# A change to a kernel

A Trainium2 kernel in Tile for eight cores. Each change is traced through the code before it is run; then its result is given, and at the end why.

## The inputs

From the reference program:

~~~python
kernel_name = 'mk_decoder_preln_d1_seqx_r4_80fc40'
~~~

The reference program's inputs, by name, type and shape, before any split over the cores:

~~~text
x: bfloat16 [8, 256, 512]
ctx_512: bfloat16 [8, 256, 128]
L0_attn_Wq: bfloat16 [512, 512]
L0_attn_Wkv: bfloat16 [512, 256]
L0_attn_Wo: bfloat16 [512, 512]
L0_attn_bo: bfloat16 [512]
L0_ffn_gate_w: bfloat16 [32, 512]
L0_ffn_gate_bias: bfloat16 [32]
L0_ffn_w1: bfloat16 [32, 512, 256]
L0_ffn_w2: bfloat16 [32, 256, 512]
L0_ffn_w3: bfloat16 [32, 512, 256]
L0_ffn_shared_gate: bfloat16 [512, 512]
L0_ffn_shared_up: bfloat16 [512, 512]
L0_ffn_shared_down: bfloat16 [512, 512]
~~~

## The kernel

This version passes the check below. Lines that stand in the diff are not repeated here, as marked.

~~~python
import ml_dtypes
import numpy as np
import concourse.bass as bass
from concourse import mybir
F32 = mybir.dt.float32
F16 = mybir.dt.float16
BF = mybir.dt.bfloat16
I32 = mybir.dt.int32
AF = mybir.ActivationFunctionType
ALU = mybir.AluOpType
AX = mybir.AxisListType
ET = mybir.EngineType
ALL8 = [list(range(8))]
MESH = ("core_a", "core_b", "hbm")
EPS = 1e-5
WARM = 40
def input_shard_spec():
    return {
        "x": (MESH, None, None),
        "ctx_512": (MESH, None, None),
        "L0_ffn_w1": (MESH, None, None),
        "L0_ffn_w2": (MESH, None, None),
        "L0_ffn_w3": (MESH, None, None),
    }
def _alibi_table():
    slopes = (2.0 ** -0.5) ** np.arange(1, 17)
    p = np.arange(128)
    keys = [128 + p, np.where(p < 64, 192 + p, p), 64 + p]
    t = np.zeros((128, 2, 2, 2, 2, 3, 64), np.float32)
    for s in range(3):
        q = 64 * (s + 1) + np.arange(64)
        d = np.abs(keys[s][:, None] - q[None, :])
        for h in range(16):
            g, j = h // 4, h % 4
            v = np.where(d > 64, np.exp(-slopes[h] * (d - 65.0)), 0.0)
            t[:, g // 2, j // 2, j % 2, g % 2, s, :] = v
    return t.reshape(128, -1).astype(np.float16)
def _const16():
# ... lines 39 to 46 stand in the diff
    rsel[:64] = (p[:64, None] % 16) == (p[None, :] % 16)
    bdiag = np.zeros((128, 32))
    bdiag[:64] = (p[:64, None] // 16) == (np.arange(32)[None, :] // 8)
    dsel = (p[:, None] // 16) == np.arange(8)[None, :]
    parts = [ident, tri, iota256, tok, iota16, iota8, rsel, bdiag, dsel]
    offs, o = [], 0
    for a in parts:
        offs.append((o, o + a.shape[1]))
        o += a.shape[1]
    return np.concatenate(parts, 1).astype(np.float16), offs
def kernel(tc, ins, outs):
    nc = tc.nc
    out = outs[0]
    c16_np, offs = _const16()
    c16_d = nc.inline_tensor(c16_np, name="c16_tab")
    ali_d = nc.inline_tensor(_alibi_table(), name="alibi_tab")
# ... lines 63 to 70 stand in the diff
        def S(shape, dt, name, pool=sb, **kw):
            return pool.tile(shape, dt, name=name, **kw)
        def P1(dt=F32, shape=None):
            ncnt[0] += 1
            return ps.tile(shape or [128, 512], dt, name=f"s1_{ncnt[0]}", tag="s1", bufs=4)
        def P2(dt=F32, shape=None):
            ncnt[0] += 1
            return ps.tile(shape or [128, 2, 512], dt, name=f"s2_{ncnt[0]}", tag="s2", bufs=2)
        mm = nc.tensor.matmul
        V, A, G = nc.vector, nc.scalar, nc.gpsimd
        x_sb = S([128, 2, 512], BF, "x_sb")
# ... lines 82 to 99 stand in the diff
        nc.sync.dma_start(out=bo[:], in_=ins["L0_attn_bo"][:].unsqueeze(0))
        gw = S([32, 512], BF, "gw")
        nc.sync.dma_start(out=gw[:], in_=ins["L0_ffn_gate_w"][:, :])
        gb16 = S([128, 32], BF, "gb16")
        nc.sync.dma_start(out=gb16[:], in_=ins["L0_ffn_gate_bias"][:].partition_broadcast(128))
        pid = nc.sync.partition_id()
        toff = S([128, 1], F32, "toff")
        nc.sync.dma_start(out=toff[:], in_=off_d[bass.ds(pid, 1), :].squeeze(0).partition_broadcast(128))
        wsg = S([128, 4, 512], BF, "wsg")
        wsu = S([128, 4, 512], BF, "wsu")
        wsd = S([128, 4, 512], BF, "wsd")
        for t, k in ((wsg, "L0_ffn_shared_gate"), (wsu, "L0_ffn_shared_up"), (wsd, "L0_ffn_shared_down")):
            nc.sync.dma_start(out=t[:], in_=ins[k][:, :].rearrange("(k p) n -> p k n", p=128))
        w13 = S([128, 2, 4, 4, 256], BF, "w13", tag="big")
        w1, w3 = w13[:, 0], w13[:, 1]
        w2 = S([128, 4, 2, 512], BF, "w2")
        nc.sync.dma_start(out=w1, in_=ins["L0_ffn_w1"][:, :, :].rearrange("e (k p) f -> p e k f", p=128))
        nc.sync.dma_start(out=w3, in_=ins["L0_ffn_w3"][:, :, :].rearrange("e (k p) f -> p e k f", p=128))
        nc.sync.dma_start(out=w2[:], in_=ins["L0_ffn_w2"][:, :, :].rearrange("e (k p) h -> p e k h", p=128))
        def cc(i):
            return c16[:, offs[i][0]:offs[i][1]]
        id16, tri, iota256, tokid, iota16, iota8, rsel, bdiag, dsel = [cc(i) for i in range(9)]
        idf = cf[:, 0:128]
        cte = cf[:, 128:160]
        one16 = S([128, 128], F16, "one16")
# ... lines 125 to 135 stand in the diff
            mm(wps[:, 0:128], lhsT=one16[:], rhs=one16[:], start=True, stop=True)
        xT = S([128, 4, 256], BF, "xT", tag="t2a")
        tp = P1(BF, [128, 4, 256])
# ... lines 139 to 177 stand in the diff
        cw = S([128, 2], F32, "cw")
# ... lines 179 to 235 stand in the diff
                (2, lo, 1, hi), (2, hi, 0, hi), (3, lo, 0, hi), (3, hi, 1, lo))):
            A.activation(out=va[dp, s, :, 0:32], in_=vps[sp, a, :].rearrange("p (g d) -> p g d", d=32), func=AF.Copy,
                         scale=r1[sp, a:a + 1])
        on = S([128, 2, 512], F16, "on", tag="t2b")
        rec1 = S([128, 2, 16], F32, "rec1")
        pts = {}
        for gp in range(2):
            for jp in range(2):
                t = P2()
                for jj in range(2):
                    j = 2 * jp + jj
                    rr = slice(32 * j, 32 * j + 32)
                    for gl in range(2):
                        g = 2 * gp + gl
                        for s in range(3):
                            c0 = (gl * 3 + s) * 64
                            mm(t[:, jj, c0:c0 + 64], lhsT=kT[rr, g, 64 * s:64 * s + 128], rhs=qT[rr, g, 64 * (s + 1):64 * (s + 2)],
                               start=True, stop=True)
                pe = S([128, 2, 2, 3, 64], F16, f"pe{gp}{jp}")
# ... lines 255 to 423 stand in the diff
        V.reciprocal(out=ws[:], in_=ws[:])
        wg16 = S([128, 2, 32], F16, "wg16")
        V.tensor_tensor(out=wg16[:], in0=wgt[:], in1=ws[:].unsqueeze(2).to_broadcast([128, 2, 32]), op=ALU.mult)
        aw = S([128, 8, 2, 32], F16, "aw")
# ... lines 428 to 433 stand in the diff
                for k in range(4):
                    mm(dst[:, f, :], lhsT=w[:, k, f * 128:(f + 1) * 128], rhs=hT[:, k, :], start=k == 0, stop=k == 3)
        th = S([128, 4, 256], F32, "th", tag="t4f")
        A.activation(out=th[:], in_=sg[:], func=AF.Tanh, scale=0.5)
        V.scalar_tensor_tensor(out=th[:], in0=th[:], scalar=1.0, in1=sg[:], op0=ALU.add, op1=ALU.mult)
        sT = S([128, 4, 256], BF, "sT", tag="t2d")
        V.scalar_tensor_tensor(out=sT[:], in0=th[:], scalar=0.5, in1=su[:], op0=ALU.mult, op1=ALU.mult)
        pidv = nc.vector.partition_id()
        mo = S([128, 16, 4], BF, "mo")
        V.tensor_copy(out=mo[:], in_=am[:].rearrange("p r a e -> p (r a) e")[:, :, bass.ds(pidv * 4, 4)])
        wo_ = S([128, 16, 4], F16, "wo_")
        V.tensor_copy(out=wo_[:], in_=aw[:].rearrange("p r a e -> p (r a) e")[:, :, bass.ds(pidv * 4, 4)])
        pe_ps = P1(F32, [128, 16, 4])
        mm(pe_ps[:], lhsT=tri, rhs=mo[:], start=True, stop=False)
        for c in range(15):
            mm(pe_ps[:, c + 1:16, :], lhsT=one16[:], rhs=mo[:, c:c + 1, :].to_broadcast([128, 15 - c, 4]),
               start=False, stop=c == 14)
        posi = S([128, 16, 4], I32, "posi")
        V.scalar_tensor_tensor(out=posi[:], in0=mo[:], scalar=-1024.0, in1=pe_ps[:], op0=ALU.mult, op1=ALU.add)
        plo, phi = S([128, 16, 4], I32, "plo"), S([128, 16, 4], I32, "phi")
        V.tensor_scalar(out=plo[:], in0=posi[:], scalar1=15, scalar2=None, op0=ALU.bitwise_and)
        V.tensor_scalar(out=phi[:], in0=posi[:], scalar1=4, scalar2=None, op0=ALU.arith_shift_right)
        oa = S([128, 16, 4, 16], F16, "oa", tag="t2e")
        obt = S([128, 16, 4, 8], F16, "obt")
        obv = S([128, 16, 2, 32], F16, "obv")
        V.tensor_tensor(out=oa[:], in0=plo[:].unsqueeze(3).to_broadcast([128, 16, 4, 16]),
                        in1=iota16.unsqueeze(1).unsqueeze(1).to_broadcast([128, 16, 4, 16]), op=ALU.is_equal)
        V.tensor_tensor(out=obt[:], in0=phi[:].unsqueeze(3).to_broadcast([128, 16, 4, 8]),
                        in1=iota8.unsqueeze(1).unsqueeze(1).to_broadcast([128, 16, 4, 8]), op=ALU.is_equal)
        V.tensor_tensor(out=obv[:, :, 0, :], in0=obt[:].rearrange("p c e j -> p c (e j)"),
                        in1=tokid.unsqueeze(2).to_broadcast([128, 16, 32]), op=ALU.mult)
        V.tensor_tensor(out=obv[:, :, 1, :].rearrange("p c (e j) -> p c e j", j=8), in0=obt[:],
                        in1=wo_[:].unsqueeze(3).to_broadcast([128, 16, 4, 8]), op=ALU.mult)
        ip = P1(F32, [128, 64])
        for c in range(16):
            mm(ip[0:64, :], lhsT=oa[:, c].rearrange("p e r -> p (e r)"), rhs=obv[:, c].rearrange("p t j -> p (t j)"),
               start=c == 0, stop=c == 15)
        im = S([64, 2, 32], F16, "im")
        V.tensor_tensor(out=im[:], in0=ip[0:64, :].rearrange("p (t j) -> p t j", t=2),
                        in1=bdiag[0:64, :].unsqueeze(1).to_broadcast([64, 2, 32]), op=ALU.mult)
        ip2 = P1(F32, [128, 8, 8])
        mm(ip2[:], lhsT=rsel[0:64, :], rhs=im[:].rearrange("p t j -> p (t j)"), start=True, stop=True)
        isel = S([128, 8, 8], F32, "isel")
        V.tensor_tensor(out=isel[:], in0=ip2[:], in1=dsel.unsqueeze(1).to_broadcast([128, 8, 8]), op=ALU.mult)
        isum = S([128, 8], F32, "isum")
        V.tensor_reduce(out=isum[:], in_=isel[:], axis=AX.X, op=ALU.add)
        gidx = S([128, 4], I32, "gidx")
# ... lines 481 to 487 stand in the diff
            ci.remote_dma_broadcast_einops(gall[:], isum[:, 0:4], remote_sem=ci.sems[0], repeat="R p e -> S p R e")
# ... lines 489 to 498 stand in the diff
                mm(acc[c][:], lhsT=sT[:, f, c * 128:(c + 1) * 128], rhs=wsd[:, f, :], start=f == 0, stop=False)
        oball = [S([128, 8, 512], BF, f"oball{e}") for e in range(4)]
        obm = [S([128, 512], BF, f"obm{e}") for e in range(4)]
        with tc.collective(replica_groups=ALL8, shared_outs=[t[:] for t in oball], sems=4, stream="o") as c3:
            for e in range(4):
                tp = P1(F16, [128, 4, 128])
                for k in range(4):
                    nc.tensor.transpose(tp[:, k, :], xg[e][:, k * 128:(k + 1) * 128], id16)
                xgT = S([128, 4, 128], F16, "xgT", wk)
                V.tensor_copy(out=xgT[:], in_=tp[:])
                hp = P2(F32, [128, 2, 2, 128])
                for i, w in enumerate((w1, w3)):
                    for f in range(2):
                        for k in range(4):
                            mm(hp[:, i, f, :], lhsT=w[:, e, k, f * 128:(f + 1) * 128], rhs=xgT[:, k, :], start=k == 0, stop=k == 3)
                tt = S([128, 2, 128], F32, "tt", wk)
                A.activation(out=tt[:], in_=hp[:, 0], func=AF.Tanh, scale=0.5)
                V.scalar_tensor_tensor(out=tt[:], in0=tt[:], scalar=1.0, in1=hp[:, 0], op0=ALU.add, op1=ALU.mult)
                hd = S([128, 2, 128], BF, "hd", wk)
                V.scalar_tensor_tensor(out=hd[:], in0=tt[:], scalar=0.5, in1=hp[:, 1], op0=ALU.mult, op1=ALU.mult)
                yp = P2()
                for f in range(2):
# ... lines 521 to 526 stand in the diff
            for c in range(2):
                for r in range(8):
                    mm(acc[c][:], lhsT=ohT[:, e, r, c * 128:(c + 1) * 128], rhs=oball[e][:, r, :], start=False, stop=e == 3 and r == 7)
        fo = S([128, 2, 512], BF, "fo")
        for c in range(2):
            V.tensor_tensor(out=fo[:, c, :], in0=acc[c][:], in1=x2[:, c, :], op=ALU.add)
        fall = S([128, 8, 2, 512], BF, "fall", tag="big")
        with tc.collective(replica_groups=ALL8, shared_outs=[fall[:]], sems=1, stream="f") as c4:
            c4.remote_dma_broadcast_einops(fall[:], fo[:], remote_sem=c4.sems[0], repeat="R p a f -> S p R a f")
            c4.wait_inc(c4.sems[0], 16, acquire=[fall[:]])
        for b in range(8):
            (nc.sync if b % 2 else nc.scalar).dma_start(out=out[b].rearrange("(a p) d -> p a d", p=128), in_=fall[:, b])
~~~

## The check

Each version is built for the chip and then run in the instruction-level simulator with its race detector on. The run must end, and the outputs must be finite and agree with the reference within bounds. A version can fail by a data race, a semaphore race, a deadlock, NaN or inf, wrong values, a read of memory that it has not written, or a refusal by the build. The simulator fills memory that was never written with NaN and refuses most reads of bytes that still belong to an earlier tile. Tile gives a tile its slot at its first write; tiles of one tag take their slots in the order in which the code first writes them, while other ready work may be reordered; a deadlock over slots is found when the kernel is built. The race detector takes semaphore waits and drains, with what follows from them, as order. Queue order serves between TensorE's matmuls and transposes, except in the row-tile case below; on another engine it does not order a compute instruction's write after an earlier compute instruction's read, whatever the distance. It also counts as data races, when nothing orders them, two engines on one PSUM bank and 32-partition quadrant, reads included; two matmuls from different row tiles of one tiling mode into one bank and quadrant; and two Pool instructions in which different Q7 cores both read or both write the same 16 partitions, the cores being counted from each operand's start partition. A wait on an engine's compute instruction covers its earlier compute instructions. Most reads of SBUF or PSUM bytes last written under another tensor's name are refused, padding included.

## Change 1, to the kernel above

~~~diff
--- before.py
+++ after.py
@@ -39,8 +39,9 @@
     p = np.arange(128)
     ident = np.eye(128)
     tri = (p[:, None] < p[None, :]).astype(np.float32)
-    iota256 = np.tile(np.arange(256)[None, :], (128, 1))
-    tok = p[:, None] + 128 * np.arange(16)[None, :] - 2047
+    iota256 = np.tile(np.concatenate([p, 1024 + p])[None, :], (128, 1))
+    c = np.arange(16)[None, :]
+    tok = p[:, None] + 128 * (c // 2) + 1024 * (c % 2) - 2047
     iota16 = np.tile(np.arange(16)[None, :], (128, 1))
     iota8 = np.tile(np.arange(8)[None, :] - 64, (128, 1))
     rsel = np.zeros((128, 128))
@@ -63,8 +64,9 @@
     cf_np = np.concatenate([np.eye(128), np.tile(1e-30 * np.arange(1, 33)[None, :], (128, 1))], 1).astype(np.float32)
     cf_d = nc.inline_tensor(cf_np, name="cf32_tab")
     idb_d = nc.inline_tensor(np.eye(128).astype(ml_dtypes.bfloat16), name="idb_tab")
-    off_d = nc.inline_tensor((2047.0 - 256.0 * np.arange(8)[:, None]).astype(np.float32), name="off_tab")
-    dx = nc.dram_tensor("x3_all", [8, 2, 128, 512], F16)
+    off_d = nc.inline_tensor((2047.0 - 128.0 * np.arange(8)[:, None]).astype(np.float32), name="off_tab")
+    dxa = nc.dram_tensor("x3_all", [2, 8, 128, 512], F16)
+    dx = [dxa[0], dxa[1]]
     with tc.sbuf_pool(name="sb", bufs=1) as sb, tc.sbuf_pool(name="wk", bufs=2) as wk, \
             tc.psum_pool(name="ps", bufs=1) as ps, tc.manual_schedule(engines={ET.PE}):
         ncnt = [0]
@@ -82,18 +84,18 @@
         nc.sync.dma_start(out=x_sb[:], in_=ins["x"][0].rearrange("(a p) d -> p a d", p=128))
         idb = S([128, 128], BF, "idb")
         nc.scalar.dma_start(out=idb[:], in_=idb_d[:])
+        wkv = S([128, 4, 256], BF, "wkv")
+        nc.sync.dma_start(out=wkv[:], in_=ins["L0_attn_Wkv"][:, :].rearrange("(k p) n -> p k n", p=128))
         wq = S([128, 4, 512], BF, "wq", tag="t4a")
         nc.sync.dma_start(out=wq[:], in_=ins["L0_attn_Wq"][:, :].rearrange("(k p) n -> p k n", p=128))
-        wkv = S([128, 4, 256], BF, "wkv")
-        nc.sync.dma_start(out=wkv[:], in_=ins["L0_attn_Wkv"][:, :].rearrange("(k p) n -> p k n", p=128))
+        cf = S([128, 160], F32, "cf")
+        nc.sync.dma_start(out=cf[:], in_=cf_d[:])
+        ali = S([128, 2, 2, 2, 2, 3, 64], F16, "ali")
+        nc.sync.dma_start(out=ali[:].rearrange("p a b c d e f -> p (a b c d e f)"), in_=ali_d[:])
         c16 = S([128, c16_np.shape[1]], F16, "c16")
         nc.sync.dma_start(out=c16[:], in_=c16_d[:])
-        cf = S([128, 160], F32, "cf")
-        nc.sync.dma_start(out=cf[:], in_=cf_d[:])
         ctx = S([128, 2, 128], BF, "ctx")
         nc.sync.dma_start(out=ctx[:], in_=ins["ctx_512"][0].rearrange("(a p) d -> p a d", p=128))
-        ali = S([128, 2, 2, 2, 2, 3, 64], F16, "ali")
-        nc.sync.dma_start(out=ali[:].rearrange("p a b c d e f -> p (a b c d e f)"), in_=ali_d[:])
         wo = S([128, 4, 512], BF, "wo", tag="t4f")
         nc.sync.dma_start(out=wo[:], in_=ins["L0_attn_Wo"][:, :].rearrange("(k p) n -> p k n", p=128))
         bo = S([1, 512], BF, "bo")
@@ -125,11 +127,17 @@
         V.memset(one16[:], 1.0)
         neghalf = S([128, 2], F32, "neghalf")
         V.memset(neghalf[:], -0.5)
-        def rstd_of(mv, name):
-            ve = S([128, 2], F32, name + "_ve")
-            V.tensor_scalar(out=ve[:], in0=mv[:, :, 1], scalar1=EPS, scalar2=None, op0=ALU.add)
-            r = S([128, 2], F32, name + "_r")
-            G.tensor_tensor(out=r[:], in0=ve[:], in1=neghalf[:], op=ALU.pow)
+        bm4 = S([128, 1], F32, "bm4")
+        V.memset(bm4[:], -4.0)
+        va = S([128, 4, 4, 33], F16, "va")
+        G.memset(va[:], 1.0)
+        vc = S([128, 2, 8, 17], BF, "vc")
+        G.memset(vc[:], 1.0)
+        def rstd_of(var, n, name):
+            ve = S([128, n], F32, name + "_ve")
+            V.tensor_scalar(out=ve[:], in0=var, scalar1=EPS, scalar2=None, op0=ALU.add)
+            r = S([128, n], F32, name + "_r")
+            G.tensor_tensor(out=r[:], in0=ve[:], in1=neghalf[:, 0:n], op=ALU.pow)
             return r
         wps = P1()
         for i in range(WARM):
@@ -139,39 +147,61 @@
         for k in range(4):
             for a in range(2):
                 nc.tensor.transpose(tp[:, k, a * 128:(a + 1) * 128], x_sb[:, a, k * 128:(k + 1) * 128], idb[:])
-        V.tensor_copy(out=xT[:, 0:2], in_=tp[:, 0:2])
-        A.copy(out=xT[:, 2:4], in_=tp[:, 2:4])
-        kTr = S([128, 8, 256], BF, "kTr")
-        ctxr = S([128, 2, 8, 8, 16], BF, "ctxr", tag="t4c")
-        for kc in range(2):
-            (V.tensor_copy if kc else A.copy)(
-                out=ctxr[:, kc], in_=ctx[:, kc].rearrange("p (g d) -> p g d", d=16).unsqueeze(2).to_broadcast([128, 8, 8, 16]))
-        for h in range(2):
-            tk = P1(BF, [128, 4, 256])
-            for gg in range(4):
-                g = 4 * h + gg
-                for kc in range(2):
-                    nc.tensor.transpose(
-                        tk[:, gg, kc * 128:(kc + 1) * 128],
-                        ctxr[:, kc, g].rearrange("p r d -> p (r d)"), idb[:])
-            (V.tensor_copy if h else A.copy)(out=kTr[:, 4 * h:4 * h + 4], in_=tk[:])
-        vc = S([128, 2, 8, 17], BF, "vc")
-        V.memset(vc[:], 1.0)
-        V.tensor_copy(out=vc[:, :, :, 0:16], in_=ctx[:].rearrange("p a (g d) -> p a g d", d=16))
+        A.copy(out=xT[:, 0:2], in_=tp[:, 0:2])
+        V.tensor_copy(out=xT[:, 2:4], in_=tp[:, 2:4])
         st1 = S([128, 2, 6], F32, "st1")
         mv1 = S([128, 2, 2], F32, "mv1")
         for a in range(2):
             V.bn_stats(out=st1[:, a, :], in_=x_sb[:, a, :])
         for a in range(2):
             V.bn_aggr(out=mv1[:, a, :], in_=st1[:, a, :])
-        r1 = rstd_of(mv1, "ln1")
+        r1 = rstd_of(mv1[:, :, 1], 2, "ln1")
         nmr = S([128, 2], F32, "nmr")
         V.scalar_tensor_tensor(out=nmr[:], in0=mv1[:, :, 0], scalar=-1.0, in1=r1[:], op0=ALU.mult, op1=ALU.mult)
+        wkr = S([128, 4, 4, 4, 32], BF, "wkr", tag="t4b")
+        V.tensor_copy(out=wkr[:], in_=wkv[:, :, 0:128].rearrange("p k (g d) -> p k g d", d=32).unsqueeze(3).to_broadcast([128, 4, 4, 4, 32]))
         sab = S([128, 2], F32, "sab")
         for a in range(2):
             junk = S([128, 512], BF, "junk", wk)
             A.activation(out=junk[:], in_=x_sb[:, a, :], func=AF.Abs, scale=r1[:, a:a + 1], bias=nmr[:, a:a + 1],
                          accum_out=sab[:, a:a + 1])
+        mps = P1()
+        for k in range(4):
+            mm(mps[0:1, 0:256], lhsT=one16[:, 0:1], rhs=xT[:, k, :], start=k == 0, stop=k == 3)
+        mrow = S([1, 256], F16, "mrow")
+        V.tensor_scalar(out=mrow[:], in0=mps[0:1, 0:256], scalar1=-1.0 / 512, scalar2=None, op0=ALU.mult)
+        cskv = S([1, 256], F16, "cskv")
+        cps = P1()
+        for k in range(4):
+            mm(cps[0:1, 0:256], lhsT=one16[:, 0:1], rhs=wkv[:, k, :], start=k == 0, stop=k == 3)
+        V.tensor_copy(out=cskv[:], in_=cps[0:1, 0:256])
+        ckr = S([1, 4, 4, 32], F16, "ckr")
+        V.tensor_copy(out=ckr[:], in_=cskv[:, 0:128].rearrange("p (g d) -> p g d", d=32).unsqueeze(2).to_broadcast([1, 4, 4, 32]))
+        kps = P2(F32, [128, 4, 256])
+        LV = slice(64, 256)
+        for g in range(4):
+            for k in range(4):
+                mm(kps[:, g, 0:192], lhsT=wkr[:, k, g].rearrange("p r d -> p (r d)"), rhs=xT[:, k, LV], start=k == 0, stop=False)
+            mm(kps[:, g, 0:192], lhsT=ckr[:, g].rearrange("p r d -> p (r d)"), rhs=mrow[:, LV], start=False, stop=True)
+        bcr = P1(F32, [128, 256])
+        for a in range(2):
+            mm(bcr[:, a * 128:(a + 1) * 128], lhsT=r1[:, a:a + 1].to_broadcast([128, 128]), rhs=idf, start=True, stop=True)
+        bc1 = S([128, 1, 256], F32, "bc1")
+        V.tensor_copy(out=bc1[:, 0, :], in_=bcr[:])
+        csq = S([1, 512], F16, "csq")
+        cps = P1()
+        for k in range(4):
+            mm(cps[0:1, :], lhsT=one16[:, 0:1], rhs=wq[:, k, :], start=k == 0, stop=k == 3)
+        A.copy(out=csq[:], in_=cps[0:1, :])
+        kT = S([128, 4, 256], F16, "kT", tag="t2e")
+        for b0, k0 in ((0, 64), (128, 0)):
+            V.tensor_tensor(out=kT[:, :, b0:b0 + 128], in0=kps[:, :, k0:k0 + 128],
+                            in1=bc1[:, :, 64 + k0:192 + k0].to_broadcast([128, 4, 128]), op=ALU.mult)
+        qps = P2(F32, [128, 4, 256])
+        for g in range(4):
+            for k in range(4):
+                mm(qps[:, g, 0:192], lhsT=wq[:, k, g * 128:(g + 1) * 128], rhs=xT[:, k, LV], start=k == 0, stop=False)
+            mm(qps[:, g, 0:192], lhsT=csq[:, g * 128:(g + 1) * 128], rhs=mrow[:, LV], start=False, stop=True)
         esb = S([128, 2], F32, "esb")
         A.activation(out=esb[:], in_=sab[:], func=AF.Exp, scale=-1.0)
         V.tensor_scalar(out=esb[:], in0=esb[:], scalar1=1.0, scalar2=None, op0=ALU.add)
@@ -179,57 +209,20 @@
         V.reciprocal(out=cw[:], in_=esb[:])
         qr = S([128, 2], F32, "qr")
         V.scalar_tensor_tensor(out=qr[:], in0=cw[:], scalar=float(32 ** -0.5), in1=r1[:], op0=ALU.mult, op1=ALU.mult)
-        mps = P1()
-        for k in range(4):
-            mm(mps[0:1, 0:256], lhsT=one16[:, 0:1], rhs=xT[:, k, :], start=k == 0, stop=k == 3)
-        mrow = S([1, 256], F16, "mrow")
-        A.activation(out=mrow[:], in_=mps[0:1, 0:256], func=AF.Copy, scale=-1.0 / 512)
-        csq = S([1, 512], F16, "csq")
-        cps = P1()
-        for k in range(4):
-            mm(cps[0:1, :], lhsT=one16[:, 0:1], rhs=wq[:, k, :], start=k == 0, stop=k == 3)
-        A.copy(out=csq[:], in_=cps[0:1, :])
-        cskv = S([1, 256], F16, "cskv")
-        cps = P1()
-        for k in range(4):
-            mm(cps[0:1, 0:256], lhsT=one16[:, 0:1], rhs=wkv[:, k, :], start=k == 0, stop=k == 3)
-        A.copy(out=cskv[:], in_=cps[0:1, 0:256])
-        qps = P2(F32, [128, 4, 256])
-        for g in range(4):
-            for k in range(4):
-                mm(qps[:, g, :], lhsT=wq[:, k, g * 128:(g + 1) * 128], rhs=xT[:, k, :], start=k == 0, stop=False)
-            mm(qps[:, g, :], lhsT=csq[:, g * 128:(g + 1) * 128], rhs=mrow[:], start=False, stop=True)
-        kps = P2(F32, [128, 4, 256])
-        wkr = S([128, 4, 4, 4, 32], BF, "wkr", tag="t4b")
-        V.tensor_copy(out=wkr[:], in_=wkv[:, :, 0:128].rearrange("p k (g d) -> p k g d", d=32).unsqueeze(3).to_broadcast([128, 4, 4, 4, 32]))
-        ckr = S([1, 4, 4, 32], F16, "ckr")
-        A.copy(out=ckr[:], in_=cskv[:, 0:128].rearrange("p (g d) -> p g d", d=32).unsqueeze(2).to_broadcast([1, 4, 4, 32]))
-        for g in range(4):
-            for k in range(4):
-                mm(kps[:, g, :], lhsT=wkr[:, k, g].rearrange("p r d -> p (r d)"), rhs=xT[:, k, :], start=k == 0, stop=False)
-            mm(kps[:, g, :], lhsT=ckr[:, g].rearrange("p r d -> p (r d)"), rhs=mrow[:], start=False, stop=True)
+        bcq = P1(F32, [128, 256])
+        for a in range(2):
+            mm(bcq[:, a * 128:(a + 1) * 128], lhsT=qr[:, a:a + 1].to_broadcast([128, 128]), rhs=idf, start=True, stop=True)
+        bc2 = S([128, 1, 256], F32, "bc2")
+        A.copy(out=bc2[:, 0, :], in_=bcq[:])
+        qT = S([128, 4, 256], F16, "qT", tag="t2d")
+        for hf in range(2):
+            V.tensor_tensor(out=qT[:, 2 * hf:2 * hf + 2, LV], in0=qps[:, 2 * hf:2 * hf + 2, 0:192],
+                            in1=bc2[:, :, LV].to_broadcast([128, 2, 192]), op=ALU.mult)
         vps = P1(F32, [128, 2, 128])
         for a in range(2):
             for k in range(4):
                 mm(vps[:, a, :], lhsT=xT[:, k, a * 128:(a + 1) * 128], rhs=wkv[:, k, 128:256], start=k == 0, stop=False)
             mm(vps[:, a, :], lhsT=mrow[:, a * 128:(a + 1) * 128], rhs=cskv[:, 128:256], start=False, stop=True)
-        bcp = P1(F32, [128, 2, 256])
-        for i, t in enumerate((qr, r1)):
-            for a in range(2):
-                mm(bcp[:, i, a * 128:(a + 1) * 128], lhsT=t[:, a:a + 1].to_broadcast([128, 128]), rhs=idf,
-                   start=True, stop=True)
-        bc = S([128, 2, 256], F32, "bc")
-        A.copy(out=bc[:], in_=bcp[:])
-        qT = S([128, 4, 256], F16, "qT", tag="t2d")
-        kT = S([128, 4, 256], F16, "kT", tag="t2e")
-        for hf in range(2):
-            V.tensor_tensor(out=qT[:, 2 * hf:2 * hf + 2], in0=qps[:, 2 * hf:2 * hf + 2],
-                            in1=bc[:, 0:1].to_broadcast([128, 2, 256]), op=ALU.mult)
-            for b0, k0 in ((0, 128), (128, 64)):
-                V.tensor_tensor(out=kT[:, 2 * hf:2 * hf + 2, b0:b0 + 128], in0=kps[:, 2 * hf:2 * hf + 2, k0:k0 + 128],
-                                in1=bc[:, 1:2, k0:k0 + 128].to_broadcast([128, 2, 128]), op=ALU.mult)
-        va = S([128, 4, 4, 33], F16, "va")
-        V.memset(va[:], 1.0)
         lo, hi = slice(0, 64), slice(64, 128)
         for i, (s, dp, a, sp) in enumerate((
                 (0, slice(0, 128), 0, slice(0, 128)), (1, slice(0, 128), 1, slice(0, 128)),
@@ -255,169 +248,234 @@
                 A.activation(out=pe[:].rearrange("p a b c d -> p a (b c d)"), in_=t[:, :, 0:384], func=AF.Exp)
                 V.tensor_tensor(out=pe[:], in0=pe[:], in1=ali[:, gp, jp], op=ALU.mult)
                 pts[gp, jp] = pe
-        for gp in range(2):
-            o0 = P1(F32, [128, 8, 33])
-            o1 = P1(F32, [128, 8, 33])
-            for gl in range(2):
-                g = 2 * gp + gl
-                for a in range(2):
-                    mm(o0[0:64, gl * 4:gl * 4 + 4, :], lhsT=one16[:, 0:64],
-                       rhs=va[:, a, g, :].unsqueeze(1).to_broadcast([128, 4, 33]), start=a == 0, stop=a == 1)
-                for j in range(4):
-                    pe = pts[gp, j // 2]
-                    for s, (o, pp) in enumerate(((o0, hi), (o1, lo), (o1, hi))):
-                        mm(o[pp, gl * 4 + j, :], lhsT=pe[:, j % 2, gl, s, :], rhs=va[:, s + 1, g, :], start=True, stop=True)
-            for a, o in enumerate((o0, o1)):
+        kTr = S([128, 8, 256], BF, "kTr")
+        ctxr = S([128, 2, 8, 8, 16], BF, "ctxr", tag="t4c")
+        for kc in range(2):
+            G.tensor_copy(out=ctxr[:, kc], in_=ctx[:, kc].rearrange("p (g d) -> p g d", d=16).unsqueeze(2).to_broadcast([128, 8, 8, 16]))
+        G.tensor_copy(out=vc[:, :, :, 0:16], in_=ctx[:].rearrange("p a (g d) -> p a g d", d=16))
+        def ctx_keys(h):
+            tk = P1(BF, [128, 4, 256])
+            for gg in range(4):
+                g = 4 * h + gg
+                for kc in range(2):
+                    nc.tensor.transpose(tk[:, gg, kc * 128:(kc + 1) * 128], ctxr[:, kc, g].rearrange("p r d -> p (r d)"), idb[:])
+            (V.tensor_copy if h else A.copy)(out=kTr[:, 4 * h:4 * h + 4], in_=tk[:])
+        x1 = S([128, 2, 512], F32, "x1")
+        hl = S([128, 2, 32, 2, 16], F16, "hl", tag="t4d")
+        q2T = S([128, 2, 8, 128], F16, "q2T")
+        oT = S([128, 2, 4, 128], F16, "oT", tag="t2c")
+        qn = S([128, 2, 512], F32, "qn", tag="t4e")
+        def av(a):
+            for gp in range(2):
+                o = P1(F32, [128, 8, 33])
+                for gl in range(2):
+                    g = 2 * gp + gl
+                    if a == 0:
+                        for c in range(2):
+                            mm(o[0:64, gl * 4:gl * 4 + 4, :], lhsT=one16[:, 0:64],
+                               rhs=va[:, c, g, :].unsqueeze(1).to_broadcast([128, 4, 33]), start=c == 0, stop=c == 1)
+                    for j in range(4):
+                        pe = pts[gp, j // 2]
+                        for s, pp in (((0, hi),), ((1, lo), (2, hi)))[a]:
+                            mm(o[pp, gl * 4 + j, :], lhsT=pe[:, j % 2, gl, s, :], rhs=va[:, s + 1, g, :], start=True, stop=True)
                 r = rec1[:, a, gp * 8:gp * 8 + 8]
                 V.reciprocal(out=r, in_=o[:, :, 32])
                 V.tensor_tensor(out=on[:, a, gp * 256:(gp + 1) * 256].rearrange("p (h d) -> p h d", d=32),
                                 in0=o[:, :, 0:32], in1=r.unsqueeze(2).to_broadcast([128, 8, 32]), op=ALU.mult)
-        oT = S([128, 4, 256], F16, "oT", tag="t2c")
-        tp = P1(F16, [128, 4, 256])
-        for k in range(4):
-            for a in range(2):
-                nc.tensor.transpose(tp[:, k, a * 128:(a + 1) * 128], on[:, a, k * 128:(k + 1) * 128], id16)
-        V.tensor_copy(out=oT[:, 0:2], in_=tp[:, 0:2])
-        A.copy(out=oT[:, 2:4], in_=tp[:, 2:4])
-        x1 = S([128, 2, 512], F32, "x1")
-        for a in range(2):
+        def proj(a):
+            tp = P1(F16, [128, 4, 128])
+            for k in range(4):
+                nc.tensor.transpose(tp[:, k, :], on[:, a, k * 128:(k + 1) * 128], id16)
+            V.tensor_copy(out=oT[:, a], in_=tp[:])
             wp = P1()
             for k in range(4):
-                mm(wp[:], lhsT=oT[:, k, a * 128:(a + 1) * 128], rhs=wo[:, k, :], start=k == 0, stop=False)
+                mm(wp[:], lhsT=oT[:, a, k, :], rhs=wo[:, k, :], start=k == 0, stop=False)
             mm(wp[:], lhsT=one16[0:1, :], rhs=bo[:], start=False, stop=True)
             V.tensor_tensor(out=x1[:, a, :], in0=wp[:], in1=x_sb[:, a, :], op=ALU.add)
-        st2 = S([128, 2, 6], F32, "st2")
-        mv2 = S([128, 2, 2], F32, "mv2")
-        for a in range(2):
-            V.bn_stats(out=st2[:, a, :], in_=x1[:, a, :])
-            V.bn_aggr(out=mv2[:, a, :], in_=st2[:, a, :])
-        r2 = rstd_of(mv2, "ln2")
-        qn = S([128, 2, 512], F32, "qn", tag="t4e")
-        hl = S([128, 2, 32, 2, 16], F16, "hl", tag="t4d")
-        for a in range(2):
-            V.tensor_scalar(out=qn[:, a, :], in0=x1[:, a, :], scalar1=mv2[:, a, 0:1], scalar2=r2[:, a:a + 1],
+            st = S([128, 6], F32, f"st2{a}")
+            mv = S([128, 2], F32, f"mv2{a}")
+            V.bn_stats(out=st[:], in_=x1[:, a, :])
+            V.bn_aggr(out=mv[:], in_=st[:])
+            r2 = rstd_of(mv[:, 1:2], 1, f"ln2{a}")
+            V.tensor_scalar(out=qn[:, a, :], in0=x1[:, a, :], scalar1=mv[:, 0:1], scalar2=r2[:, 0:1],
                             op0=ALU.subtract, op1=ALU.mult)
             q3 = qn[:, a, :].rearrange("p (h d) -> p h d", d=16)
-            A.copy(out=hl[:, a, :, 0, :], in_=q3)
+            if a == 0:
+                A.copy(out=hl[:, a, :, 0, :], in_=q3)
+            else:
+                G.tensor_copy(out=hl[:, a, :, 0, :], in_=q3)
             V.tensor_tensor(out=hl[:, a, :, 1, :], in0=q3, in1=hl[:, a, :, 0, :], op=ALU.subtract)
-        q2T = S([128, 8, 256], F16, "q2T")
-        for h in range(2):
-            tq = P1(F16, [128, 4, 256])
-            for gg in range(4):
-                g = 4 * h + gg
-                for a in range(2):
-                    nc.tensor.transpose(tq[:, gg, a * 128:(a + 1) * 128],
-                                        hl[:, a, 4 * g:4 * g + 4].rearrange("p h t d -> p (h t d)"), id16)
-            V.tensor_copy(out=q2T[:, 4 * h:4 * h + 2], in_=tq[:, 0:2])
-            A.copy(out=q2T[:, 4 * h + 2:4 * h + 4], in_=tq[:, 2:4])
+        def q2(a):
+            tq = P1(F16, [128, 8, 128])
+            for g in range(8):
+                nc.tensor.transpose(tq[:, g, :], hl[:, a, 4 * g:4 * g + 4].rearrange("p h t d -> p (h t d)"), id16)
+            if a == 0:
+                V.tensor_copy(out=q2T[:, a, 0:4], in_=tq[:, 0:4])
+                A.copy(out=q2T[:, a, 4:8], in_=tq[:, 4:8])
+            else:
+                V.tensor_copy(out=q2T[:, a], in_=tq[:])
         x2 = S([128, 2, 512], F32, "x2")
         rec2 = S([128, 2, 32], F32, "rec2")
-        st3 = S([128, 2, 8, 6], F32, "st3")
-        units = [(g, jp) for g in range(8) for jp in range(2)]
-        sps, avps = {}, {}
+        st3 = S([128, 2, 4, 6], F32, "st3")
+        mv3 = S([128, 2, 2], F32, "mv3")
+        x3h = S([128, 2, 512], F16, "x3h")
+        gwT = S([128, 4, 32], BF, "gwT")
+        csg = S([128, 32], F32, "csg")
+        gbf = S([128, 32], F32, "gbf")
+        scr = S([128, 2, 32], F32, "scr")
+        mk = S([128, 2, 32], BF, "mk")
+        sps, avps, lgs, r3s = {}, {}, {}, {}
+        def gate_consts():
+            tg = P1(BF, [128, 4, 32])
+            for k in range(4):
+                nc.tensor.transpose(tg[:, k, :], gw[:, k * 128:(k + 1) * 128], idb[0:32, 0:32])
+            V.tensor_copy(out=gwT[:], in_=tg[:])
+            tc_ = P1(F32, [128, 32])
+            for k in range(4):
+                mm(tc_[:], lhsT=one16[:], rhs=gwT[:, k, :], start=k == 0, stop=k == 3)
+            V.tensor_copy(out=csg[:], in_=tc_[:])
+            V.tensor_copy(out=gbf[:], in_=gb16[:])
         def scores(u):
-            g, jp = units[u]
+            a, gp, jp = u // 8, (u % 8) // 2, u % 2
             t = P2()
-            for jj in range(2):
-                rr = slice(32 * (2 * jp + jj), 32 * (2 * jp + jj) + 32)
+            for gl in range(2):
                 for kc in range(2):
-                    mm(t[:, jj, kc * 256:(kc + 1) * 256], lhsT=kTr[rr, g, kc * 128:(kc + 1) * 128], rhs=q2T[rr, g, :],
-                       start=True, stop=True)
-            p2 = S([128, 2, 2, 256], F16, "p2", wk, bufs=3)
-            A.activation(out=p2[:].rearrange("p a b c -> p a (b c)"), in_=t[:], func=AF.Exp, scale=0.25, bias=bm4[:])
+                    for jj in range(2):
+                        rr = slice(32 * (2 * jp + jj), 32 * (2 * jp + jj) + 32)
+                        g = 2 * gp + gl
+                        c0 = (gl * 2 + kc) * 128
+                        mm(t[:, jj, c0:c0 + 128], lhsT=kTr[rr, g, kc * 128:(kc + 1) * 128], rhs=q2T[rr, a, g, :],
+                           start=True, stop=True)
+            p2 = S([128, 2, 2, 2, 128], F16, "p2", wk, bufs=3)
+            A.activation(out=p2[:].rearrange("p a g b c -> p a (g b c)"), in_=t[:], func=AF.Exp, scale=0.25, bias=bm4[:])
             sps[u] = p2
-        bm4 = S([128, 1], F32, "bm4")
-        V.memset(bm4[:], -4.0)
+        def avs(u):
+            a, gp, jp = u // 8, (u % 8) // 2, u % 2
+            if jp == 0:
+                avps[a, gp] = P1(F32, [128, 2, 4, 17])
+            t = avps[a, gp]
+            for gl in range(2):
+                for jj in range(2):
+                    for kc in range(2):
+                        mm(t[:, gl, 2 * jp + jj, :], lhsT=sps[u][:, jj, gl, kc, :], rhs=vc[:, kc, 2 * gp + gl, :],
+                           start=kc == 0, stop=kc == 1)
+        def fin(a, gp):
+            t = avps[a, gp]
+            r = rec2[:, a, 8 * gp:8 * gp + 8]
+            V.reciprocal(out=r, in_=t[:, :, :, 16].rearrange("p g h -> p (g h)"))
+            tmp = S([128, 8, 16], F32, "xtmp", wk)
+            V.tensor_tensor(out=tmp[:], in0=t[:, :, :, 0:16].rearrange("p g h d -> p (g h) d"),
+                            in1=r.unsqueeze(2).to_broadcast([128, 8, 16]), op=ALU.mult)
+            sl = slice(gp * 128, gp * 128 + 128)
+            last = a == 1 and gp == 3
+            V.tensor_tensor(out=x2[:, a, sl], in0=tmp[:].rearrange("p h d -> p (h d)"), in1=x1[:, a, sl], op=ALU.add)
+            if last:
+                A.copy(out=xh[:, a, sl], in_=x2[:, a, sl])
+            else:
+                G.tensor_copy(out=xh[:, a, sl], in_=x2[:, a, sl])
+            V.bn_stats(out=st3[:, a, gp, :], in_=x2[:, a, sl])
+            (V if last else G).tensor_tensor(out=xl[:, a, sl], in0=x2[:, a, sl], in1=xh[:, a, sl], op=ALU.subtract)
+        def xtr(a, gp):
+            sl = slice(gp * 128, gp * 128 + 128)
+            tx = P1(F16, [128, 2, 128])
+            nc.tensor.transpose(tx[:, 0, :], xh[:, a, sl], id16)
+            nc.tensor.transpose(tx[:, 1, :], xl[:, a, sl], id16)
+            V.tensor_copy(out=x2T[:, a, gp], in_=tx[:])
+        def logits(a):
+            lg = P1(F32, [128, 32])
+            for gp in range(4):
+                for i in range(2):
+                    mm(lg[:], lhsT=x2T[:, a, gp, i, :], rhs=gwT[:, gp, :], start=gp + i == 0, stop=gp + i == 4)
+            lgs[a] = lg
+        def stats3(a):
+            V.bn_aggr(out=mv3[:, a, :], in_=st3[:, a])
+            r3s[a] = rstd_of(mv3[:, a, 1:2], 1, f"ln3{a}")
+        def norm3(a):
+            if a == 0:
+                V.tensor_scalar(out=x3h[:, a, :], in0=x2[:, a, :], scalar1=mv3[:, a, 0:1], scalar2=r3s[a][:, 0:1],
+                                op0=ALU.subtract, op1=ALU.mult)
+            else:
+                nm = S([128, 1], F32, "nm3")
+                V.scalar_tensor_tensor(out=nm[:], in0=mv3[:, a, 0:1], scalar=-1.0, in1=r3s[a][:], op0=ALU.mult, op1=ALU.mult)
+                A.activation(out=x3h[:, a, :], in_=x2[:, a, :], func=AF.Identity, scale=r3s[a][:, 0:1], bias=nm[:, 0:1])
+            with tc.collective(replica_groups=ALL8, shared_outs=[dx[a][:]], sems=1, stream=f"x{a}") as c1:
+                c1.remote_dma_broadcast_einops(dx[a][:], x3h[:, a, :], remote_sem=c1.sems[0], repeat="R p f -> S R p f")
+                c1.wait_inc(c1.sems[0], 16, acquire=[dx[a][:]])
+        def htr(a):
+            tp = P1(F16, [128, 4, 128])
+            for k in range(4):
+                nc.tensor.transpose(tp[:, k, :], x3h[:, a, k * 128:(k + 1) * 128], id16)
+            V.tensor_copy(out=hT[:, :, a * 128:(a + 1) * 128], in_=tp[:])
+        def gate(a):
+            def T(shape, n):
+                return S(shape, F32, f"{n}{a}")
+            u, sc, scb, g8, gs, gt, gm, sel, tv = (T([128, 32], "gu"), T([128, 32], "gsc"), T([128, 32], "gscb"), T([128, 4, 8], "g8"),
+                                                   T([128, 8], "gs"), T([128, 8], "gt"), T([128, 4], "gm"), T([128, 32], "gsel"), T([128, 8], "gtv"))
+            V.memset(gs[:], -3e38)
+            V.scalar_tensor_tensor(out=u[:], in0=csg[:], scalar=mv3[:, a, 0:1], in1=lgs[a][:], op0=ALU.mult, op1=ALU.subtract)
+            A.activation(out=sc[:], in_=u[:], func=AF.Exp, scale=r3s[a][:, 0:1])
+            V.tensor_scalar(out=sc[:], in0=sc[:], scalar1=1.0, scalar2=None, op0=ALU.add)
+            V.reciprocal(out=scr[:, a, :], in_=sc[:])
+            V.tensor_tensor(out=scb[:], in0=scr[:, a, :], in1=gbf[:], op=ALU.add)
+            for i in range(4):
+                V.max(out=g8[:, i, :], in_=scb[:, i * 8:i * 8 + 8])
+            V.tensor_tensor(out=gs[:, 0:4], in0=g8[:, :, 0], in1=g8[:, :, 1], op=ALU.add)
+            V.max(out=gt[:], in_=gs[:])
+            V.tensor_scalar(out=gm[:], in0=gs[:, 0:4], scalar1=gt[:, 1:2], scalar2=None, op0=ALU.is_ge)
+            V.tensor_tensor(out=sel[:].rearrange("p (g e) -> p g e", e=8), in0=scb[:].rearrange("p (g e) -> p g e", e=8),
+                            in1=gm[:].unsqueeze(2).to_broadcast([128, 4, 8]), op=ALU.mult)
+            V.tensor_tensor(out=sel[:], in0=sel[:], in1=cte, op=ALU.subtract)
+            V.max(out=tv[:], in_=sel[:])
+            V.tensor_scalar(out=mk[:, a, :], in0=sel[:], scalar1=tv[:, 3:4], scalar2=None, op0=ALU.is_ge)
+        av(0)
+        ctx_keys(0)
+        proj(0)
+        av(1)
+        ctx_keys(1)
+        q2(0)
         scores(0)
-        for u, (g, jp) in enumerate(units):
+        scores(1)
+        proj(1)
+        avs(0)
+        scores(2)
+        avs(1)
+        xh = S([128, 2, 512], F16, "xh", tag="t2a")
+        xl = S([128, 2, 512], F16, "xl", tag="t2c")
+        x2T = S([128, 2, 4, 2, 128], F16, "x2T", tag="t4e")
+        hT = S([128, 4, 256], F16, "hT", tag="t2b")
+        fin(0, 0)
+        q2(1)
+        gate_consts()
+        for u in range(2, 16):
             if u + 1 < 16:
                 scores(u + 1)
-            if jp == 0:
-                avps[g] = P1(F32, [128, 2, 4, 17])
-            t = avps[g]
-            for jj in range(2):
-                for a in range(2):
-                    for kc in range(2):
-                        mm(t[:, a, 2 * jp + jj, :], lhsT=sps[u][:, jj, kc, a * 128:(a + 1) * 128], rhs=vc[:, kc, g, :],
-                           start=kc == 0, stop=kc == 1)
-            if jp == 1:
-                r = rec2[:, :, 4 * g:4 * g + 4]
-                V.reciprocal(out=r, in_=t[:, :, :, 16])
-                tmp = S([128, 2, 4, 16], F32, "xtmp", wk)
-                V.tensor_tensor(out=tmp[:], in0=t[:, :, :, 0:16], in1=r.unsqueeze(3).to_broadcast([128, 2, 4, 16]), op=ALU.mult)
-                sl = slice(g * 64, g * 64 + 64)
-                V.tensor_tensor(out=x2[:, :, sl], in0=tmp[:].rearrange("p a h d -> p a (h d)"), in1=x1[:, :, sl], op=ALU.add)
-                for a in range(2):
-                    V.bn_stats(out=st3[:, a, g, :], in_=x2[:, a, sl])
-        mv3 = S([128, 2, 2], F32, "mv3")
-        for a in range(2):
-            V.bn_aggr(out=mv3[:, a, :], in_=st3[:, a])
-        r3 = rstd_of(mv3, "ln3")
-        x3 = S([128, 2, 512], F32, "x3", tag="t4e")
-        x3h = S([128, 2, 512], F16, "x3h")
-        x3l = S([128, 2, 512], F16, "x3l", tag="t2c")
-        for a in range(2):
-            V.tensor_scalar(out=x3[:, a, :], in0=x2[:, a, :], scalar1=mv3[:, a, 0:1], scalar2=r3[:, a:a + 1],
-                            op0=ALU.subtract, op1=ALU.mult)
-            A.copy(out=x3h[:, a, :], in_=x3[:, a, :])
-            V.tensor_tensor(out=x3l[:, a, :], in0=x3[:, a, :], in1=x3h[:, a, :], op=ALU.subtract)
-        with tc.collective(replica_groups=ALL8, shared_outs=[dx[:]], sems=1, stream="x") as c1:
-            c1.remote_dma_broadcast_einops(dx[:], x3h[:], remote_sem=c1.sems[0], repeat="R p a f -> S R a p f")
-            c1.wait_inc(c1.sems[0], 16, acquire=[dx[:]])
-        gwT = S([128, 4, 32], BF, "gwT")
-        tg = P1(BF, [128, 4, 32])
-        for k in range(4):
-            nc.tensor.transpose(tg[:, k, :], gw[:, k * 128:(k + 1) * 128], idb[0:32, 0:32])
-        V.tensor_copy(out=gwT[:], in_=tg[:])
-        gbf = S([128, 32], F32, "gbf")
-        V.tensor_copy(out=gbf[:], in_=gb16[:])
-        hT, lT = S([128, 4, 256], F16, "hT", tag="t2a"), S([128, 4, 256], F16, "lT", tag="t2b")
-        for src, dst in ((x3h, hT), (x3l, lT)):
-            tp = P1(F16, [128, 4, 256])
-            for k in range(4):
-                for a in range(2):
-                    nc.tensor.transpose(tp[:, k, a * 128:(a + 1) * 128], src[:, a, k * 128:(k + 1) * 128], id16)
-            V.tensor_copy(out=dst[:, 0:2], in_=tp[:, 0:2])
-            A.copy(out=dst[:, 2:4], in_=tp[:, 2:4])
-        lg = P1(F32, [128, 2, 32])
-        for a in range(2):
-            for i, t in enumerate((hT, lT)):
-                for k in range(4):
-                    mm(lg[:, a, :], lhsT=t[:, k, a * 128:(a + 1) * 128], rhs=gwT[:, k, :], start=i + k == 0, stop=i + k == 4)
-        sc = S([128, 2, 32], F32, "sc")
-        A.activation(out=sc[:], in_=lg[:], func=AF.Exp, scale=-1.0)
-        V.tensor_scalar(out=sc[:], in0=sc[:], scalar1=1.0, scalar2=None, op0=ALU.add)
-        scr = S([128, 2, 32], F32, "scr")
-        V.reciprocal(out=scr[:], in_=sc[:])
-        scb = S([128, 2, 32], F32, "scb")
-        V.tensor_tensor(out=scb[:], in0=scr[:], in1=gbf[:].unsqueeze(1).to_broadcast([128, 2, 32]), op=ALU.add)
-        g8 = S([128, 8, 8], F32, "g8")
-        for i in range(8):
-            V.max(out=g8[:, i, :], in_=scb[:, i // 4, (i % 4) * 8:(i % 4) * 8 + 8])
-        gs = S([128, 2, 8], F32, "gs")
-        V.memset(gs[:], -3e38)
-        V.tensor_tensor(out=gs[:, :, 0:4], in0=g8[:, :, 0].rearrange("p (a g) -> p a g", a=2),
-                        in1=g8[:, :, 1].rearrange("p (a g) -> p a g", a=2), op=ALU.add)
-        gt = S([128, 2, 8], F32, "gt")
-        tv = S([128, 2, 8], F32, "tv")
-        gm = S([128, 2, 4], F32, "gm")
-        sel = S([128, 2, 32], F32, "sel")
-        mk = S([128, 2, 32], BF, "mk")
-        wgt = S([128, 2, 32], F32, "wgt")
-        ws = S([128, 2], F32, "ws")
-        for a in range(2):
-            V.max(out=gt[:, a, :], in_=gs[:, a, :])
-        V.tensor_tensor(out=gm[:], in0=gs[:, :, 0:4], in1=gt[:, :, 1:2].to_broadcast([128, 2, 4]), op=ALU.is_ge)
-        V.tensor_tensor(out=sel[:].rearrange("p a (g e) -> p a g e", e=8), in0=scb[:].rearrange("p a (g e) -> p a g e", e=8),
-                        in1=gm[:].unsqueeze(3).to_broadcast([128, 2, 4, 8]), op=ALU.mult)
-        V.tensor_tensor(out=sel[:], in0=sel[:], in1=cte.unsqueeze(1).to_broadcast([128, 2, 32]), op=ALU.subtract)
-        for a in range(2):
-            V.max(out=tv[:, a, :], in_=sel[:, a, :])
-        V.tensor_tensor(out=mk[:], in0=sel[:], in1=tv[:, :, 3:4].to_broadcast([128, 2, 32]), op=ALU.is_ge)
+            avs(u)
+            a, gp = u // 8, (u % 8) // 2
+            if u % 2 == 1:
+                fin(a, gp)
+            elif u != 8:
+                xtr(a, gp - 1)
+            if u == 7:
+                stats3(0)
+            if u == 8:
+                xtr(0, 3)
+                norm3(0)
+            if u == 9:
+                logits(0)
+                gate(0)
+            if u == 11:
+                htr(0)
+        stats3(1)
+        xtr(1, 3)
+        logits(1)
+        gate(1)
         am = S([128, 8, 2, 32], BF, "am")
         with tc.collective(replica_groups=ALL8, shared_outs=[am[:]], sems=1, stream="m") as c2:
             c2.remote_dma_broadcast_einops(am[:], mk[:], remote_sem=c2.sems[0], repeat="R p a e -> S p R a e")
             c2.wait_inc(c2.sems[0], 16, acquire=[am[:]])
+        norm3(1)
+        wgt = S([128, 2, 32], F32, "wgt")
+        ws = S([128, 2], F32, "ws")
         V.tensor_tensor(out=wgt[:], in0=scr[:], in1=mk[:], op=ALU.mult)
         V.tensor_reduce(out=ws[:], in_=wgt[:], axis=AX.X, op=ALU.add)
         V.tensor_scalar(out=ws[:], in0=ws[:], scalar1=1e-20, scalar2=0.5, op0=ALU.add, op1=ALU.mult)
@@ -428,6 +486,7 @@
         with tc.collective(replica_groups=ALL8, shared_outs=[aw[:]], sems=1, stream="w") as cw_:
             cw_.remote_dma_broadcast_einops(aw[:], wg16[:], remote_sem=cw_.sems[0], repeat="R p a e -> S p R a e")
             cw_.wait_inc(cw_.sems[0], 16, acquire=[aw[:]])
+        htr(1)
         sg, su = P2(F32, [128, 4, 256]), P2(F32, [128, 4, 256])
         for dst, w in ((sg, wsg), (su, wsu)):
             for f in range(4):
@@ -481,7 +540,7 @@
         V.tensor_scalar(out=gidx[:], in0=isum[:, 0:4], scalar1=2047.0, scalar2=None, op0=ALU.add)
         xg = [S([128, 512], F16, f"xg{e}") for e in range(4)]
         for e in range(4):
-            G.indirect_dma_start(out=xg[e][:], out_offset=None, in_=dx[:].rearrange("r a p f -> (r a p) f"),
+            G.indirect_dma_start(out=xg[e][:], out_offset=None, in_=dxa[:].rearrange("a r p f -> (a r p) f"),
                                  in_offset=bass.IndirectOffsetOnAxis(ap=gidx[:, e:e + 1], axis=0))
         gall = S([128, 8, 4], F32, "gall")
         with tc.collective(replica_groups=ALL8, shared_outs=[gall[:]], sems=1, stream="i") as ci:
@@ -489,10 +548,6 @@
             ci.wait_inc(ci.sems[0], 16, acquire=[gall[:]])
         gloc = S([128, 8, 4], F32, "gloc")
         V.tensor_scalar(out=gloc[:], in0=gall[:], scalar1=toff[:, 0:1], scalar2=None, op0=ALU.add)
-        ohT = S([128, 4, 8, 256], F16, "ohT")
-        for e in range(4):
-            for r in range(8):
-                V.tensor_scalar(out=ohT[:, e, r, :], in0=iota256, scalar1=gloc[:, r, e:e + 1], scalar2=None, op0=ALU.is_equal)
         acc = [P1(), P1()]
         for c in range(2):
             for f in range(4):
@@ -521,6 +576,10 @@
                     mm(yp[:, 0, :], lhsT=hd[:, f, :], rhs=w2[:, e, f, :], start=f == 0, stop=f == 1)
                 A.activation(out=obm[e][:], in_=yp[:, 0, :], func=AF.Copy, scale=isum[:, 4 + e:5 + e])
                 c3.remote_dma_broadcast_einops(oball[e][:], obm[e][:], remote_sem=c3.sems[e], repeat="R p f -> S p R f")
+            ohT = S([128, 4, 8, 256], F16, "ohT")
+            for e in range(4):
+                for r in range(8):
+                    V.tensor_scalar(out=ohT[:, e, r, :], in0=iota256, scalar1=gloc[:, r, e:e + 1], scalar2=None, op0=ALU.is_equal)
             for e in range(4):
                 c3.wait_inc(c3.sems[e], 16, acquire=[oball[e][:]])
         for e in range(4):
~~~

### Trace

1. The diff in its order.
   - Tables: `iota256`, `tok` and `off_d` are renumbered, and `dxa` becomes [2, 8, 128, 512] with `dx` as two halves.
   - Load DMAs are reordered.
   - `bm4`, `va` and `vc` are set early; `rstd_of` gains a width `n`.
   - Queries and keys: columns 64 to 255 only; `bc` splits into `bc1` and `bc2`.
   - Attention, projection, second attention, norm and gate become functions per half `a`.
   - Tags: `xh` t2a, `xl` and `oT` t2c, `x2T` t4e, `hT` t2b.
   - Collectives "x0" and "x1" replace "x"; the gather reads `dxa`; `ohT` moves inside `c3`.

2. Do the new token numbers agree? The column is c = 2r + a, so `tok` is p + 128r + 1024a − 2047. Flattened `(a r p)` gives row 1024a + 128r + p. First (r=0, a=0, p=0): −2047, gather row 0. Middle (r=3, a=1, p=5): 1024+384+5 = 1413. Last: 2047. Every integer up to 2048 is exact in F16. For core q, `gloc` is 1024a + 128(r−q) + p. An own token gives p or 1024+p, as `iota256` has it. A foreign one with a=0 is at most 896+127 = 1023 and, when nonnegative, at least 128; with a=1 it is at least 128 and misses 1024..1151. An empty slot reads row 2047 with weight 0. The numbering holds.

3. Are the narrowed keys right? `kps` column i is token 64+i. For (b0,k0) = (0,64), columns 64..191 are tokens 128..255, scaled by `bc1` 128:256. For (128,0) they are tokens 64..191, scaled by 64:192. That is the old content of `kT`. `qT` columns 0..63 stay unwritten; the reads are `64 * (s + 1):64 * (s + 2)`, s=0 being 64:128 and s=2 192:256, so none touches them. Each `g` group finishes before the next opens; two groups per 2 KiB bank are therefore safe, since `start` clears bits and not data.

4. Is any K/Q operand missing? `mrow`, `ckr` and `csq` each precede their matmul in the code. `bcr` reads `r1`, and `bcq` reads `qr`, written just above. In `kT` one operand is PSUM and one SBUF; the Trainium skill's PSUM page permits one PSUM tensor input to VectorE.

5. Early memsets: `va` is set on Pool, then ScalarE fills 0:32 of each row; column 32 keeps 1.0. `vc` gets 0:16 from a later Pool copy on the same partitions. Neither Pool access touches PSUM. Tile tracks both overwrites.

6. First attention: a=0 writes partitions 0..63 with the two-step uniform sum and 64..127 from s=0; a=1 writes lo from s=1 and hi from s=2. All 128 rows of both `o` tiles are written before `V.reciprocal`. `on[:, a]` is complete before `proj(a)`.

7. Row tiles in `scores`: could two meet in one bank? `t` is [128,2,512] F32, so `jj` selects the bank, and the row tile is 2·jp+jj. With jp=0, bank 0 gets only tile 0 and bank 1 only tile 1. Offsets `c0` run 0, 128, 256, 384, ending at 512. The slot's next user waits for the Exp read. No bank sees two row tiles unordered.

8. Second attention indices: p2 is [jj, gl, kc, q], matching c0 = (gl·2+kc)·128. `avs` takes `sps[u][:, jj, gl, kc, :]` and writes head 2jp+jj of gl. `fin` merges (g h), stride 68 = 4·17, giving heads 8gp..8gp+7 and columns gp·128. u=0: a=0, gp=0, jp=0. u=7: gp=3, jp=1, then `fin(0,3)`, `stats3(0)`. u=15: `fin(1,3)`. `st3` receives four sets per half.

9. Is every `xtr` run once? u=2,4,6 give (0,0),(0,1),(0,2); u=8 gives (0,3); u=10,12,14 give (1,0),(1,1),(1,2); after the loop (1,3). Each follows its `fin`. `logits(0)` at u=9 follows `xtr(0,3)`, and `gate_consts` ran earlier.

10. Can slots deadlock? s1 has four. At u=8 `avps[1,0]` is open and `tx` is drained by one copy. At u=9 `lg` opens after `fin(1,0)`, which needs only earlier PE work. At u=11 `htr(0)` similar. p2 has three slots: `scores(0..2)` fill them with only `avs(0)` run; `scores(3)` takes slot 0, freed by `avs(0)`, earlier on PE. s2: `scores(2)` waits on Exp 0, which needs a free p2 slot and has one. No cycle.

11. Reused SBUF tags: `xh` follows `xT`, last read by `vps`. `xl` follows `oT`, last read in `proj(1)`. `x2T` follows `qn`, also last read in `proj(1)`. `hT` follows `on`, last read in `proj(1)`. `proj(1)` precedes `fin(0, 0)`, the first new writer. Sizes match: 2048 or 4096 bytes. New tiles add only small rows; `x3`, `x3l` and `lT` go.

12. Two engines on one bank: `q2(0)` has VectorE and ScalarE read halves of `tq`, 8·128·2 = 2048 bytes, one bank. That would be a conflict if concurrent; Tile serialises same-bank pairs of two engines within a tensor, so it closes. `xT` likewise.

13. Gate algebra: u = csg·mean − lg, then exp(r3·u) = exp(−r3(lg − mean·csg)), the negated logit of the normalised row. `csg` sums `gwT` over features through `one16`. `lg` adds hi and lo: `start` at gp+i=0 only (0,0), `stop` at 4 only (3,1). `gs` 4..7 hold −3e38, so `gt[:, 1:2]` is the second group. `mk` and `scr` halves are both written before `c2` and `wgt`.

14. Collectives: does the gather see both halves? "x0" writes `dx[0][:]`, "x1" `dx[1][:]`, disjoint views of `dxa`; each has its own semaphore and a `wait_inc(c1.sems[0], 16, acquire=[dx[a][:]])`. The gather reads `dxa[:]`, same tensor, covering both acquired ranges. Pattern `R p f -> S R p f` fits [8,128,512]. Each core sends before it waits, in one order: x0, m, x1, w. Whether the builder accepts a half of a DRAM tensor as a shared output is not decided by a printed line; nothing printed refuses it.

15. `ohT` is now written after the expert loop on VectorE and read after the waits; `gloc` precedes it. `hT` is full once `htr(1)` runs, before the `sg` matmuls. `AF.Identity` on ScalarE with pointer scale and bias is a legal form, and `nm` is written just above it.

16. Weighing: nothing followed reaches a failure. The riskiest new access is the gather over `dxa` after two separate collectives; the `acquire=[dx[a][:]]` lines on the same DRAM tensor close it, with tracking across the sliced views as the residual doubt. The forecast is that the version passes.

Verdict before the run: it passes the check (chance of passing: 77 in 100).

### Result

The version passed the check.

## Why change 1 passed

A near version read memory that it had not written, or went out of bounds:

~~~text
concourse.bass_interp.WorkerFailure: Worker process crashed during simulation: 1 (exit code 1), 2 (exit code 1), 3 (exit code 1), 4 (exit code 1), 5 (exit code 1), 6 (exit code 1), 7 (exit code 1), 8 (exit code 1)
Worker 1 raised RuntimeError: Attempt to read data for sbuf tensor x2T_413 (id: 69) accessed memory that's potentially conflicting with
- qn_406 (line 74, id: 62)
(The other workers' errors are in this exception's `raised`, and on stderr.)
~~~

From that version to this one:

~~~diff
--- before.py
+++ after.py
@@ -319,9 +319,5 @@
         st3 = S([128, 2, 4, 6], F32, "st3")
         mv3 = S([128, 2, 2], F32, "mv3")
-        xh = S([128, 2, 512], F16, "xh", tag="t2a")
-        xl = S([128, 2, 512], F16, "xl", tag="t2c")
-        x2T = S([128, 2, 4, 2, 128], F16, "x2T", tag="t4e")
         x3h = S([128, 2, 512], F16, "x3h")
-        hT = S([128, 4, 256], F16, "hT", tag="t2b")
         gwT = S([128, 4, 32], BF, "gwT")
         csg = S([128, 32], F32, "csg")
@@ -444,4 +440,8 @@
         scores(2)
         avs(1)
+        xh = S([128, 2, 512], F16, "xh", tag="t2a")
+        xl = S([128, 2, 512], F16, "xl", tag="t2c")
+        x2T = S([128, 2, 4, 2, 128], F16, "x2T", tag="t4e")
+        hT = S([128, 4, 256], F16, "hT", tag="t2b")
         fin(0, 0)
         q2(1)
@@ -454,5 +454,5 @@
             if u % 2 == 1:
                 fin(a, gp)
-            elif u > 2 and u != 8:
+            elif u != 8:
                 xtr(a, gp - 1)
             if u == 7:
~~~

The place that could most easily break is the filling of `x2T`. `logits(a)` reads `x2T[:, a, gp, i, :]` for all four `gp`, and only `xtr(a, gp)` writes them. In the loop, an even `u` calls `xtr(a, gp - 1)`, so `xtr(0, 0)` can come only from `u` = 2, where `a` is 0 and `gp` is 1. The line `elif u != 8:` lets that trip through. `u` = 4 and 6 give (0,1) and (0,2), and `u` = 8 gives (0,3) under its own test.

The near version had `elif u > 2 and u != 8:`, which drops exactly that call. `x2T[:, 0, 0]` was then never written, and its bytes in tag "t4e" still belonged to `qn`. The message names that pair: a read of `x2T_413` that conflicts with `qn_406`. The reader is likely the first `logits(0)` matmul, since the message names no instruction.

The rule comes from the check: most reads of SBUF or PSUM bytes last written under another tensor's name are refused. The moved `S(...)` calls do not decide it, because a tile takes its slot at its first write, and `qn` was declared before `x2T` in both versions.

On a chip. No chip run of this version is shown, and a pass in the simulator leaves that open.

The trace in hindsight. Step 9 decided it by listing the calls: "u=2,4,6 give (0,0),(0,1),(0,2)", then (0,3) at `u` = 8, with the second half complete after the loop. Step 11 adds that `qn` is last read in `proj(1)`, before `x2T` is written. Recounted, the eight `xtr` calls cover both halves once, and 4096 bytes for `x2T` equals `qn`. Step 14 left open whether the builder takes a half of a DRAM tensor as a shared output; the pass settles that it does for `dx[0]` and `dx[1]`, and that the gather over `dxa` is ordered after both.

To carry over. When a loop is software-pipelined with some trips peeled in front, list for each slice of a buffer the trip that writes it, above all the first trip left in the loop, before the code that reads all slices. In a reused tag a skipped slice still holds the earlier tile's bytes.
